# A change to a kernel

A Trainium2 kernel in raw Bass. Each change is traced through the code before it is run; then its result is given, and at the end why.

## The inputs

From the reference program:

~~~python
kernel_name = 'mk_decoder_postln_d2_seqx_r8_69ee01'
~~~

The reference program's inputs, by name, type and shape:

~~~text
x: float32 [32, 128, 128]
ctx_1024: float32 [32, 128, 128]
L0_attn_ln1_g: float32 [128]
L0_attn_ln1_b: float32 [128]
L0_attn_Wqkv: float32 [128, 384]
L0_attn_bqkv: float32 [384]
L0_attn_Wo: float32 [128, 128]
L0_attn_bo: float32 [128]
L0_attn_ln2_g: float32 [128]
L0_attn_ln2_b: float32 [128]
L0_attn_W1: float32 [128, 512]
L0_attn_b1: float32 [512]
L0_attn_W2: float32 [512, 128]
L0_attn_b2: float32 [128]
L0_xattn_W_Q: float32 [16, 128, 8]
L0_xattn_W_K: float32 [16, 128, 8]
L0_xattn_W_V: float32 [16, 128, 8]
L0_xattn_g_w: float32 [128, 128]
L0_xattn_g_b: float32 [128]
L0_xattn_out_w: float32 [128, 128]
L0_xattn_out_b: float32 [128]
L0_ffn_norm1_w: float32 [128]
L0_ffn_norm2_w: float32 [128]
L0_ffn_wq: float32 [128, 128]
L0_ffn_wk: float32 [128, 128]
L0_ffn_wv: float32 [128, 128]
L0_ffn_wo: float32 [128, 128]
L0_ffn_router_w: float32 [128, 8]
L0_ffn_sh_gate: float32 [128, 256]
L0_ffn_sh_up: float32 [128, 256]
L0_ffn_sh_down: float32 [256, 128]
L0_ffn_e_gate: float32 [8, 128, 256]
L0_ffn_e_up: float32 [8, 128, 256]
L0_ffn_e_down: float32 [8, 256, 128]
L1_attn_inW_f: float32 [512, 128]
L1_attn_convW_f: float32 [256, 1, 4]
L1_attn_convB_f: float32 [256]
L1_attn_xpW_f: float32 [40, 256]
L1_attn_dtW_f: float32 [256, 8]
L1_attn_dtB_f: float32 [256]
L1_attn_Alog_f: float32 [256, 16]
L1_attn_Dp_f: float32 [256]
L1_attn_outW_f: float32 [128, 256]
L1_attn_inW_b: float32 [512, 128]
L1_attn_convW_b: float32 [256, 1, 4]
L1_attn_convB_b: float32 [256]
L1_attn_xpW_b: float32 [40, 256]
L1_attn_dtW_b: float32 [256, 8]
L1_attn_dtB_b: float32 [256]
L1_attn_Alog_b: float32 [256, 16]
L1_attn_Dp_b: float32 [256]
L1_attn_outW_b: float32 [128, 256]
L1_xattn_W_Q: float32 [128, 128]
L1_xattn_W_K: float32 [128, 128]
L1_xattn_W_V: float32 [128, 128]
L1_xattn_W_O: float32 [128, 128]
L1_ffn_w_gate: float32 [384, 128]
L1_ffn_w_up: float32 [384, 128]
L1_ffn_w_down: float32 [128, 384]
~~~

## The kernel

This version passes the check below. Parts that the changes do not touch are left out, as marked.

~~~python
from contextlib import ExitStack
import numpy as np
import concourse.bass as bass
from concourse import mybir
ALU = mybir.AluOpType
ACT = mybir.ActivationFunctionType
F32 = mybir.dt.float32
BF16 = mybir.dt.bfloat16
U32 = mybir.dt.uint32
AX_X = mybir.AxisListType.X
B, T, D = 32, 128, 128
G = 4
NG = B // G
GT = G * T
BANK = 512
H, HD = 16, D // 16
# ... lines 17 to 30 left out
    def sb(self, name, shape, dt=F32):
        return self.stack.enter_context(self.nc.sbuf_tensor(f"{self.stage}_{name}", shape, dt))
    def ps(self, name, shape, dt=F32):
        return self.stack.enter_context(self.nc.psum_tensor(f"{self.stage}_{name}", shape, dt))
    def sem(self, name):
        semaphore = self.nc.alloc_semaphore(f"{self.stage}_{name}")
        COUNTED.append(semaphore)
        return semaphore
class Ahead:
# ... lines 40 to 43 left out
    def bring(self, dst, src):
        self.loads.append((dst, src))
    def issue(self, sp):
        for dst, src in self.loads:
# ... lines 48 to 52 left out
class Steps:
    def __init__(self, engine, sem, base=0, per_loop=0):
        self.engine, self.sem, self.base, self.n, self.per_loop = engine, sem, base, 0, per_loop
# ... lines 56 to 58 left out
    def settle(self):
        self.engine.wait_ge(self.sem, self.base + self.n)
# ... lines 61 to 80 left out
def all_rows(vector, n=128):
    return bass.AP(vector.tensor, vector.offset, [[0, n]] + list(vector.ap))
# ... lines 83 to 86 left out
def repeat(ap, n):
    return bass.AP(ap.tensor, ap.offset, [ap.ap[0], [0, n]] + list(ap.ap[1:]))
class Norm:
# ... lines 90 to 127 left out
    def apply_on_scalar(self, nc, act, x, out, n, done):
        act.wait_ge(self.rstd_ready, n + 1)
        nc.scalar.activation(self.minus_mean[:], self.moments[:, :, 0], ACT.Copy, scale=-1.0).then_inc(self.shift_step, 1)
        act.wait_ge(self.shift_step, n * (G + 1) + 1)
        for b in range(G):
            nc.scalar.activation(x[:, b, :], x[:, b, :], ACT.Identity, bias=self.minus_mean[:, b:b + 1]).then_inc(self.shift_step, 1)
        act.wait_ge(self.shift_step, (n + 1) * (G + 1))
        for b in range(G):
            nc.scalar.activation(out(b), x[:, b, :], ACT.Copy, scale=self.rstd[:, b:b + 1]).then_inc(done, 1)
class Parts:
# ... lines 138 to 156 left out
    def put_first(self, nc, slot, qk):
        whole = qk.rearrange("p (n h d) -> p n h d", n=2, d=HD)
        some = lambda n: bn(whole[:, n, 0, 0:1], (HD, H), (0, 3), (1, HD))
        nc.scalar.copy(self.slots(slot, 0, 0, 3, 3), some(0)).then_inc(self.first_ready, 1)
        nc.scalar.copy(self.slots(slot, 1, 0, 1, 3), some(1)).then_inc(self.first_ready, 1)
# ... lines 162 to 171 left out
    def put_second(self, nc, slot):
        nc.scalar.copy(self.slots(slot, 0, 1, 3, 2), self.twice(0)).then_inc(self.second_ready, 1)
        nc.scalar.copy(self.slots(slot, 1, 3, 1, 2), self.twice(1)).then_inc(self.second_ready, 1)
# ... lines 175 to 187 left out
def all_steps(engine, before, step, after=2):
# ... lines 189 to 195 left out
def attention(nc, stage, x_all, y_all, c, p, rope):
    PAIRS, HALF, NS, SLOTS, RING, TOPS = H // 2, 64, 3, 6, 3, 4
    with ExitStack() as stack:
# ... lines 199 to 204 left out
        before = Norm(m, "before", rms=not rope)
# ... lines 206 to 239 left out
        prepared = m.sem("prepared")
        ones_ready = m.sem("ones_ready")
        xn_ready = m.sem("xn_ready")
        filled = [m.sem(f"filled{bank}") for bank in range(2)]
        taken = [m.sem(f"taken{bank}") for bank in range(2)]
# ... lines 245 to 269 left out
        PREPARED = 3
# ... lines 271 to 357 left out
        def _(pe):
            def fill(key, emit):
                bank, n = AT[key]
                if n > 0:
                    pe.wait_ge(taken[bank], n)
                emit(ps_r[:, bank, :]).then_inc(filled[bank], 1)
# ... lines 364 to 370 left out
            def project(name, n, which):
                if which == 0:
                    bank, at = AT[("x", n)]
                    pe.wait_ge(taken[bank], at + 1)
                    if n == 0:
                        pe.wait_ge(loaded, ALL_LOADED)
                fill((name, n), lambda dst: nc.tensor.matmul(dst, w_qk[:, which, :], xnT[:, n % RING, :], start=True, stop=True))
# ... lines 378 to 422 left out
            def values(b):
                slot = b // G % 2
                if b % G == 0:
                    bank, at = AT[("v", b // G)]
                    pe.wait_ge(taken[bank], at + 1)
# ... lines 428 to 444 left out
            def turn_top(b):
                pe.wait_ge(split_ready, b + 1)
                if b == 0:
                    pe.wait_ge(prepared, PREPARED)
# ... lines 449 to 456 left out
            def output(n):
                bank, at = AT[("a", n)]
                pe.wait_ge(taken[bank], at + 1)
# ... lines 460 to 492 left out
        def _(act):
            act.wait_ge(loaded, ALL_LOADED)
            def take(key, emit):
                bank, n = AT[key]
                act.wait_ge(filled[bank], n + 1)
                emit(ps_r[:, bank, :]).then_inc(taken[bank], 1)
            def copy_x(n):
                if n >= RING:
                    bank, at = AT[("v", n - RING)]
                    act.wait_ge(filled[bank], at + 1)
# ... lines 503 to 510 left out
            def split_first(n, which):
                if rope:
                    act.wait_ge(compact_ready[which], n + 1)
                else:
                    bank, at = AT[("qk"[which], n)]
                    act.wait_ge(taken[bank], at + 1)
                if n > 0:
                    act.wait_ge(written[which], 16 * 2 * n)
                nc.scalar.copy(split[:, which, 0, :], compact[:, which, :]).then_inc(first_ready[which], 1)
            def split_second(n, which):
                act.wait_ge(rest_ready[which], n + 1)
                nc.scalar.copy(split[:, which, 1, :], rest[:, which, :]).then_inc(second_ready[which], 1)
            def exponentiate(b, x):
                if x == 0 and b >= 2:
                    act.wait_ge(pv_ready, b - 1)
                for n, r in enumerate((1, 0)):
                    act.wait_ge(e_filled, 4 * b + 2 * x + n + 1)
                    nc.scalar.activation(e[:, b % 2, 2 * x + r, :, :].rearrange("p j t -> p (j t)"), ps_e[:, r, :, :].rearrange("p j t -> p (j t)"),
                                         ACT.Exp, scale=HD ** -0.5).then_inc(e_ready, 1)
            def copy_u(b):
# ... lines 531 to 533 left out
                nc.scalar.copy(attU[:, b % 2, :, :], ps_o[:].rearrange("p (k t) -> p k t", k=NK)).then_inc(attU_ready, 1)
# ... lines 535 to 538 left out
            def write_top(b):
                bank, at = AT[("t", b)]
                act.wait_ge(taken[bank], at + 1)
# ... lines 542 to 570 left out
        def _(pool):
            pool.memset(v_wide[:, :, :, :, HD + 1:QUAD], 0.0).then_inc(prepared, 1)
            pool.memset(v_wide[:, :, :, :, HD], 1.0).then_inc(prepared, 1)
            before.root(nc, pool, c, 0)
            pool.wait_ge(loaded, ALL_LOADED)
            def add_halves(n, which):
                for name in ("qk"[which], "qk"[which] + "r"):
                    bank, at = AT[(name, n)]
                    pool.wait_ge(taken[bank], at + 1)
# ... lines 580 to 586 left out
            def split_top(b):
                pool.wait_ge(top_ready, 4 * b + 4)
                if b >= 2:
                    bank, at = AT[("t", b - 2)]
                    pool.wait_ge(filled[bank], at + 1)
# ... lines 592 to 599 left out
            for s in range(FIRST, LAST + 1):
# ... lines 601 to 612 left out
                if rope and r == 3 and whole(n - LAG_O):
                    g = n - LAG_O
                    bank, at = AT[("o", g)]
                    pool.wait_ge(taken[bank], at + 1)
                    y = y_all[:, g * G:(g + 1) * G, :]
                    nc.gpsimd.tensor_tensor(y, y, repeat(b_o[:], G), ALU.add).then_inc(y_done, 1)
# ... lines 619 to 621 left out
        def _(dve):
            steps = Steps(dve, dve_steps)
            nc.vector.tensor_scalar(minus[:], c.ident[:], -1.0, None, ALU.mult).then_inc(prepared, 1)
            def norm(n, part):
# ... lines 626 to 630 left out
                else:
                    if n > 0:
                        bank, at = AT[("x", n - 1)]
                        dve.wait_ge(filled[bank], at + 1)
# ... lines 635 to 641 left out
            def turn_half(name, n, which, part):
# ... lines 643 to 645 left out
                dve.wait_ge(filled[bank], at + 1)
                lanes = lambda t: t.rearrange("p (g t) -> p g t", g=G)
                dst, table = ((straight, cosT), (turned, sinT))[part]
                nc.vector.scalar_tensor_tensor(out=lanes(dst[:, which, :]), in0=lanes(ps_r[:, bank, :]), scalar=b_qk[:, 2 * which + part:2 * which + part + 1],
                                               in1=repeat(table[:], G), op0=ALU.add, op1=ALU.mult).then_inc(taken[bank], 1)
            def copy_v(n):
# ... lines 652 to 654 left out
                dve.wait_ge(filled[bank], at + 1)
# ... lines 656 to 661 left out
                last.then_inc(taken[bank], 1)
            def divide(b):
                dve.wait_ge(turned_back, b + 1)
                if b >= 2 * G and b % G == 0:
                    bank, at = AT[("a", b // G - 2)]
                    dve.wait_ge(filled[bank], at + 1)
# ... lines 668 to 672 left out
            def add_x(n):
                bank, at = AT[("o", n)]
                dve.wait_ge(filled[bank], at + 1)
                rows = slice(n * G, (n + 1) * G)
                nc.vector.tensor_tensor(y_all[:, rows, :], ps_r[:, bank, :].rearrange("p (g d) -> p g d", g=G), x_all[:, rows, :], ALU.add).then_inc(taken[bank], 1)
# ... lines 678 to 707 left out
            dve.wait_ge(taken[bank], at + 1)
U = 2
def gelu_ffn(nc, stage, x_all, y_all, c, p):
    F = 4 * D
    KF = F // 128
    with ExitStack() as stack:
# ... lines 714 to 717 left out
        before = [Norm(m, f"before{u}") for u in range(U)]
        after = [Norm(m, f"after{u}") for u in range(U)]
# ... lines 720 to 774 left out
        def _(act):
            w.wait(act)
            def copy_turned(i):
                for u in range(U):
                    act.wait_ge(yn_turned, i * U + u + 1)
                    nc.scalar.activation(ynT[:, u, :], ps_a[:, u, :], ACT.Identity, bias=gain[:, 1:2], scale=gain[:, 0:1]).then_inc(ynT_ready, 1)
            def step(i, more):
                for u in range(U):
                    for k in range(KF):
                        act.wait_ge(h_ready, (i * U + u) * KF + k + 1)
                        nc.scalar.activation(hidden[:, u, k, :], ps_h[:, k, :], ACT.Gelu, bias=b1[:, k:k + 1]).then_inc(gelu_ready, 1)
# ... lines 786 to 790 left out
        def _(pool):
# ... lines 792 to 794 left out
            def step(i, more):
# ... lines 796 to 798 left out
                for u in range(U):
# ... lines 800 to 802 left out
                    nc.gpsimd.tensor_tensor(skip[:, u, :, :], skip[:, u, :, :], repeat(b2[:], G), ALU.add).then_inc(skip_ready, 1)
# ... lines 804 to 839 left out
def retention(nc, stage, x_all, ctx_dram, c, p):
    with ExitStack() as stack:
# ... lines 842 to 852 left out
        gate = m.sb("gate", [T, G, D])
# ... lines 854 to 861 left out
        after = Norm(m, "after")
        ps_s = m.ps("ps_s", [T, NJ, NK, T])
        ps_t = m.ps("ps_t", [T, 2, BANK])
# ... lines 865 to 973 left out
        def _(act):
            def step(i, b):
                if exists(i, b + 1):
                    for at, dst in enumerate((parts.qT, parts.kT)):
                        act.wait_ge(turn_filled, (i * G + b + 1) * 2 + at + 1)
                        nc.scalar.copy(dst[:, (b + 1) % 2, :, :], ps_t[:, at, :].bitcast(BF16)).then_inc(turn_taken, 1)
                    act.wait_ge(proj_taken, i * G + b + 2)
                    nc.scalar.activation(gate[:, (b + 1) % G, :], gate_in[:, (b + 1) % 2, :], ACT.Silu).then_inc(gate_ready, 1)
# ... lines 982 to 988 left out
                if exists(i, b - 1):
                    act.wait_ge(pv_ready, i * G + b)
                    nc.scalar.copy(retT[:], ps_o[:, 0, :]).then_inc(retT_ready, 1)
                if exists(i, b - 2) or exists(i, b + 3):
# ... lines 993 to 995 left out
                    nc.scalar.copy(inT[:, a0:a1, :], ps_a[:, a0 * T:a1 * T]).then_inc(turned_copied, 1)
# ... lines 997 to 1116 left out
def moe(nc, stage, x_all, y_all, c, p):
    E, F = 8, 256
    KF = F // 128
    ORDER = [E] + list(range(E))
    with ExitStack() as stack:
# ... lines 1122 to 1128 left out
        before = Norm(m, "before", rms=True)
        after = Norm(m, "after")
# ... lines 1131 to 1143 left out
        at = m.sb("at", [T, G, 2])
# ... lines 1145 to 1149 left out
        W, BLOCK = 3 * 3 * D, 32
# ... lines 1151 to 1262 left out
        def _(act):
            act.wait_ge(loaded, ALL_LOADED)
            def copy_turned(n):
                act.wait_ge(yn_turned, n + 1)
                nc.scalar.activation(ynT[:, n % 2, :], ps_a[:], ACT.Copy, scale=gain[:, 0:1]).then_inc(ynT_ready, 1)
# ... lines 1268 to 1467 left out
LOG1P_PAIRS = ((-2.3216868965700623, 0.43240693515853734), (-1.4247360163770746, 2.7021040781646755), (-0.08225193472242764, 3.257469309635712), (1.009357716033338, 1.1060625663063521))
class Fills:
    def __init__(self, base, bank=0):
        self.base, self.bank, self.n = base, bank, 0
    def next(self):
        self.n += 1
# ... lines 1474 to 1481 stand in the diff
    SLOTS = 4
    H_SLOTS = 8
    AHEAD = 2
    DIAG_AHEAD = 2
    HT = T // 2
    with ExitStack() as stack:
# ... lines 1488 to 1496 stand in the diff
        bc = m.sb("bc", [R + 2 * N, 2, 2, G // 2, T])
        c_rows = nc.dram_tensor(f"{stage}_c_rows", (2, N, 2, G // 2 * T), F32).ap()
        pre = m.sb("pre", [128, DT, GT])
        soft = m.sb("soft", [128, DT, GT])
        poly = m.sb("poly", [128, DT, GT])
        square = c.y_all[:].rearrange("p (k t g) d -> p k t (g d)", k=len(LOG1P_PAIRS), t=DT)
        centre = m.sb("centre", [128, len(LOG1P_PAIRS)])
# ... lines 1504 to 1516 left out
        after = Norm(m, "after")
        ps_b = m.ps("ps_b", [128, 2, 2, C2, G // 2, T])
        ps_y = m.ps("ps_y", [128, 2, GT])
        ps_t = m.ps("ps_t", [128, 2, BANK])
        prepared = m.sem("prepared")
# ... lines 1522 to 1527 stand in the diff
        act_steps = m.sem("act_steps")
        square_ready = m.sem("square_ready")
        silu_ready = m.sem("silu_ready")
# ... lines 1531 to 1540 left out
        g_ready = m.sem("g_ready")
        x_ready = m.sem("x_ready")
        dve_steps = m.sem("dve_steps")
# ... lines 1544 to 1552 stand in the diff
        def fillings(d, s, more):
            head = d == 0 or more
            n = (s == AT_OUT and d == 0)
            return n + head * (2 * (s == AT_BC) + (s in AT_DELTA) + (s in AT_DUT)) + more * ((s == AT_X and d == 0) + (s in AT_CONV) + (s in AT_Z))
        def fillings_before(d, s, more=True):
# ... lines 1558 to 1563 stand in the diff
            def write_rows(d, copied):
                sp.wait_ge(taken, copied)
                sp.dma_start(c_rows[d].rearrange("n o t -> n (o t)"), bc[R + N:R + 2 * N, d, :, :, :].rearrange("n o g t -> n (o g t)")).then_inc(c_written, 16)
            def spread_rows(d, chunk, written=None):
                for o in range(2):
                    if o == 1 and written is not None:
                        sp.wait_ge(c_written, written)
                    sp.dma_start(c_all[:, chunk % SLOTS, o, :, :, :].rearrange("p n g t -> p n (g t)"),
                                 all_rows(c_rows[d, chunk * C2:(chunk + 1) * C2, o, :])).then_inc(c_ready[chunk % SLOTS], 16)
            def group(i, more, first=False):
# ... lines 1574 to 1595 left out
        def _(pe):
            w.wait(pe)
            def fill(f, emit):
                seq, bank = f.next()
                pe.wait_ge(taken, seq + 1)
                emit(ps_t[:, bank, :]).then_inc(filled, 1)
                return seq
            def turn_x(f, n):
                def emit(dst):
                    for b in range(G):
# ... lines 1606 to 1623 stand in the diff
                        last = nc.tensor.matmul(dst[0:R + 2 * N, :], w_bc[:, d, t, :], u[:, d, t, :], start=(t == 0), stop=(t == DT - 1))
                    return last
                fill(f, emit)
            def half_of(src, d, t, at, odd):
                first = (at // 2 * 2 + odd) * T + at % 2 * HT
                return src[:, d, t, first:first + HT]
            def b_columns(f, d):
                def emit(dst):
                    for at in range(G):
                        for t in range(DT):
                            for odd in range(2):
                                last = nc.tensor.matmul(dst[odd * HT:(odd + 1) * HT, at * N:(at + 1) * N], half_of(u, d, t, at, odd), w_bc[:, d, t, R:R + N],
# ... lines 1636 to 1676 left out
            def output(f, n, part):
                bank = (f.bank + f.n) % 2
                if part == 0:
                    pe.wait_ge(g_ready, n * 2 + 2)
                    pe.wait_ge(taken, f.base + f.n + 1)
# ... lines 1682 to 1686 left out
                if part == 1:
                    f.next()
                    nc.tensor.matmul(ps_t[:, bank, :], twice[:], x_all[:, n * G:(n + 1) * G, :], start=False, stop=True, skip_group_check=True).then_inc(filled, 1)
            def copied(f):
                pe.wait_ge(taken, f.base + f.n + ALL_TAKEN)
            def group(i, more, first=False):
                f = Fills(i * PER + PRO, PRO)
                for d in range(2):
                    head = d == 0 or more
                    nd = 1 - d
# ... lines 1697 to 1703 stand in the diff
                            turn_x(f, i + 1)
                        if head:
                            if s == AT_BC:
# ... lines 1707 to 1709 left out
                            for t in range(DT):
                                if s == AT_DELTA[t]:
                                    if t == 0:
                                        copied(f)
                                    delta_in(f, nd, t)
                                if s == AT_DUT[t]:
                                    pe.wait_ge(du_ready, i * 2 + d + 2)
# ... lines 1717 to 1730 stand in the diff
                            output(f, i - 1, s - AT_OUT + 1)
                        if s % DT == 1 and not (first and d == 0 and s < LAG):
                            if s == LAG:
                                if not (first and d == 0):
# ... lines 1735 to 1737 left out
                            sum_states(q - LAG, (s - LAG) % S)
                    if not head:
                        sum_states(i * (2 * S) + d * S + S - DT, S - DT)
                return f
            f = Fills(0)
# ... lines 1743 to 1764 stand in the diff
            copied(f)
            b_rows(0, 0, 0, 0, spare=True)
            assert f.n == PRO
            group(0, True, first=True)
# ... lines 1769 to 1774 left out
        def _(act):
            w.wait(act)
            act.sem_inc(taken, ALL_TAKEN)
            act.wait_ge(prepared, PREPARED)
            def take(f, emit):
                seq, bank = f.next()
                act.wait_ge(filled, seq + 1)
                emit(ps_t[:, bank, :]).then_inc(taken, 1)
            def halve(f):
                take(f, lambda src: nc.scalar.activation(total[:], src.rearrange("p (g d) -> p g d", g=G), ACT.Copy, scale=0.5))
            def finish(n):
                after.apply_on_scalar(nc, act, total, lambda b: x_all[:, n * G + b, :], n, x_ready)
# ... lines 1787 to 1798 stand in the diff
                act.wait_ge(taken, f.base + f.n + ALL_TAKEN)
                nc.scalar.activation(uz[:, d, :, :], xz[:], ACT.Silu).then_inc(silu_ready, 1)
            def copy_bc(f, d):
                take(f, lambda src: nc.scalar.copy(bc[:, d, :, :, :], src[0:R + 2 * N, :].rearrange("n (g o t) -> n o g t", g=G // 2, o=2)))
            def copy_b(f, d):
                take(f, lambda src: nc.scalar.copy(b_col[:, d, :, :], src[:, 0:G * N].rearrange("p (g n) -> p g n", g=G)))
            def copy_du(f, d, t):
                take(f, lambda src: nc.scalar.copy(duT[:, d, t, :, :], src.rearrange("p (g d) -> p g d", g=G)))
            def softplus(f, steps, d, t, n):
# ... lines 1808 to 1810 left out
                if t == DT - 1:
                    act.wait_ge(taken, f.base + f.n + ALL_TAKEN)
# ... lines 1813 to 1817 left out
                    for k in range(len(LOG1P_PAIRS)):
                        nc.scalar.activation(square[:, k, :, :], soft[:], ACT.Square, bias=centre[:, k:k + 1]).then_inc(square_ready, 1)
# ... lines 1820 to 1827 left out
            def group(i, more, first=False):
                f = Fills(i * PER + PRO, PRO)
                steps = Steps(act, act_steps, i * 4 + 2, 4)
                for d in range(2):
                    head = d == 0 or more
                    nd = 1 - d
                    for s in range(S):
# ... lines 1835 to 1840 left out
                        if s == AT_X and d == 0 and more:
                            copy_x(f)
                        if head:
                            if s == AT_SILU:
                                if not (first and d == 0):
                                    act.wait_ge(g_ready, i * 2 + d)
                                silu(f, nd)
                            if s == AT_BC:
                                copy_bc(f, nd)
                                copy_b(f, nd)
                            for t in range(DT):
# ... lines 1852 to 1857 stand in the diff
                                if s == AT_CONV[t]:
                                    copy_u(f, d, t)
                                if s == AT_Z[t]:
# ... lines 1861 to 1863 left out
                        if s == AT_FINISH and d == 0 and not first:
                            finish(i - 1)
                return f
            f = Fills(0)
# ... lines 1868 to 1873 stand in the diff
            copy_bc(f, 0)
            copy_b(f, 0)
            nc.scalar.activation(a_neg[:], a_log[:], ACT.Exp).then_inc(pre_exp, 1)
            steps = Steps(act, act_steps)
            for t in range(DT):
# ... lines 1879 to 1884 stand in the diff
                copy_du(f, 0, t)
            act.wait_ge(delta_ready, 1)
            act.wait_ge(a_ready, 1)
            for q in range(AHEAD):
                exps(q, 0, q, spare=True)
            group(0, True, first=True)
            for i in range(1, NG - 1):
                group(i, True)
            f = group(NG - 1, False)
            halve(f)
            finish(NG - 1)
# ... lines 1896 to 1902 stand in the diff
            flat = lambda t: t.rearrange("p o n g t -> p (o n g t)")
            def spread_b(d, set_chunk):
                chunk = set_chunk % CH
# ... lines 1906 to 1911 left out
            def group(i, more, first=False):
                for d in range(2):
                    head = d == 0 or more
                    for s in range(S):
# ... lines 1916 to 1918 left out
                        if s % DT == 0:
                            ahead = s // DT + DIAG_AHEAD
                            if ahead == CH and head:
                                pool.wait_ge(taken, taken_by(i, fillings_before(d, AT_BC + 1, more)))
# ... lines 1923 to 1931 left out
            pool.wait_ge(prepared, PREPARED)
            pool.wait_ge(taken, 1 + 2 * DT + 2 + ALL_TAKEN)
# ... lines 1934 to 1936 left out
            group(0, True, first=True)
            for i in range(1, NG - 1):
                group(i, True)
            group(NG - 1, False)
            after.root(nc, pool, c, NG - 1)
# ... lines 1942 to 1949 stand in the diff
            dve.sem_inc(prepared, 1)
            for d in range(2):
                for t in range(DT):
                    nc.vector.tensor_scalar(skip_diag[:, d, t, :], halves[:], d_skip[:, d, t:t + 1], None, ALU.mult).then_inc(prepared, 1)
            for k in range(len(LOG1P_PAIRS)):
# ... lines 1955 to 1960 stand in the diff
                    steps.then(nc.vector.scalar_tensor_tensor(out=poly[:], in0=square[:, k, :, :], scalar=LOG1P_PAIRS[k][1], in1=poly[:] if k else soft[:],
                                                              op0=ALU.add, op1=ALU.mult))
                    steps.settle()
# ... lines 1964 to 1971 left out
            def total_of(steps, n, copied):
                dve.wait_ge(taken, copied)
                after.take_moments(nc, steps, total[:])
            def group(i, more, steps, first=False):
                for d in range(2):
                    head = d == 0 or more
                    nd = 1 - d
                    for s in range(S):
                        q = i * (2 * S) + d * S + s
                        dve.wait_ge(b_ready, q + 1)
                        dve.wait_ge(decay_ready, q + 1)
                        if not (first and d == 0 and s < H_SLOTS):
                            dve.wait_ge(y_done, i * S + (d * S + s - H_SLOTS) // DT + 1)
                        row = lambda t: t.rearrange("p o n g t -> p (o n g t)")
                        nc.vector.tensor_tensor_scan(row(h[:, s % H_SLOTS, :, :, :, :]), row(decay[:, s % SLOTS, :, :, :, :]), row(ps_b[:, s % 2, :, :, :, :]), 0.0, ALU.mult, ALU.add).then_inc(h_ready, 1)
                        if s == AT_GATE and not (first and d == 0):
                            gating(nd, i * 2 + d - 1)
                        if head:
                            if s in AT_LOG:
# ... lines 1991 to 2005 stand in the diff
            assert steps.n == FIRST
            for i in range(1, NG - 1):
                steps = Steps(dve, dve_steps, i * per_loop + HEAD + FIRST - per_loop, per_loop)
# ... lines 2009 to 2013 left out
            total_of(steps, NG - 1, taken_by(NG - 1, fillings_before(1, S, False) + 1))
def cross_attention(nc, stage, x_all, ctx_dram, c, p):
# ... lines 2016 to 2021 left out
    with ExitStack() as stack:
# ... lines 2023 to 2029 left out
        xT = m.sb("xT", [D, GT])
# ... lines 2031 to 2040 left out
        after = Norm(m, "after")
        ps_s = m.ps("ps_s", [T, NJ, XK, N2])
        ps_t = m.ps("ps_t", [T, 2, BANK])
# ... lines 2044 to 2048 left out
        filled = m.sem("filled")
        taken = m.sem("taken")
# ... lines 2051 to 2069 left out
        ALL_TAKEN = 2
# ... lines 2071 to 2074 left out
        def _(sp):
# ... lines 2076 to 2078 left out
            for i in range(1, NG):
                sp.wait_ge(filled, (i - 1) * PER + 2)
                sp.dma_start(ctx[:], ctx_dram[:, i * G:(i + 1) * G, :]).then_inc(group_in, 16)
        @block.tensor
        def _(pe):
            def fill(seq, emit):
                pe.wait_ge(taken, seq + 1)
                emit(ps_t[:, seq % 2, :]).then_inc(filled, 1)
# ... lines 2087 to 2096 left out
            def project(i):
                pe.wait_ge(taken, i * PER + 2 + ALL_TAKEN)
                for o, (w, src) in enumerate(((w_q, xT), (w_q, xT), (w_k, ctxT), (w_k, ctxT))):
                    k = o % 2
                    fill(i * PER + 2 + o, lambda dst: nc.tensor.matmul(dst, w[:, k * XD:k * XD + T], src[:], start=True, stop=True))
            def values_in(i):
                if i >= 3:
                    pe.wait_ge(total_ready, i - 2)
                pe.wait_ge(taken, i * PER + 2 + ALL_TAKEN)
# ... lines 2106 to 2109 left out
            def scores(n):
                i, pair = n // PAIRS, n % PAIRS
                if pair == 0:
                    pe.wait_ge(taken, (i + 1) * PER + ALL_TAKEN)
# ... lines 2114 to 2178 left out
        def _(act):
            act.sem_inc(taken, ALL_TAKEN)
            def copy_out(seq, dst):
                act.wait_ge(filled, seq + 1)
                nc.scalar.copy(dst, ps_t[:, seq % 2, :]).then_inc(taken, 1)
            def exp(n):
                act.wait_ge(shifted, n + 1)
                nc.scalar.activation(e[:, n % E_SLOTS, :, :], e[:, n % E_SLOTS, :, :], ACT.Exp, scale=XD ** -0.5).then_inc(exp_ready, 1)
            def copy_attention(n):
                act.wait_ge(values_ready, n + 1)
                nc.scalar.copy(attT[:, n % PAIRS, :], ps_o[:, 0, :]).then_inc(att_ready, 1)
# ... lines 2190 to 2211 left out
        def _(pool):
# ... lines 2213 to 2221 left out
            def weigh(n):
                pool.wait_ge(inv_ready, n + 1)
                nc.gpsimd.tensor_tensor(e[:, n % E_SLOTS, :, :], e[:, n % E_SLOTS, :, :], repeat(inv[:, n % 2, :], XH), ALU.mult).then_inc(att_w_ready, 1)
# ... lines 2225 to 2233 left out
        def _(dve):
            steps = Steps(dve, dve_steps)
            def shift(n):
# ... lines 2237 to 2242 left out
                nc.vector.tensor_tensor(e[:, n % E_SLOTS, :, :], s, repeat(top[:, n % 2, :], XH), ALU.subtract).then_inc(shifted, 1)
# ... lines 2244 to 2267 left out
def quant_ffn(nc, stage, x_all, out_dram, c, p):
    F = 3 * 128
    KF = F // 128
# ... lines 2271 to 2273 left out
    with ExitStack() as stack:
# ... lines 2275 to 2280 left out
        scale = m.sb("scale", [128, 5])
# ... lines 2282 to 2289 left out
        gate = m.sb("gate", [128, NG, KF, GT])
# ... lines 2291 to 2295 left out
        after = [Norm(m, f"after{u}") for u in range(2)]
# ... lines 2297 to 2379 left out
        def _(act):
            act.wait_ge(w_turned, 1)
            nc.scalar.copy(w_T[:], ps_f[:, 0, :, 0:F]).then_inc(wT_ready, 1)
            def copy_x(n):
                act.wait_ge(xq_turned, n + 1)
                nc.scalar.copy(xqT[:, n % 2, :], ps_x[:, n % 2, :]).then_inc(xqT_ready, 1)
            def copy_ff(n):
                for w, dst in ((W_GATE, gate), (W_UP, up)):
                    for k in range(KF):
                        act.wait_ge(ff_ready, n * 2 * KF + w * KF + k + 1)
                        nc.scalar.copy(dst[:, n, k, :], ps_f[:, w, k, :]).then_inc(ff_taken, 1)
            def sigmoid(n):
# ... lines 2392 to 2397 left out
                nc.scalar.activation(s, s, ACT.Identity, bias=magic[:, 0:1], scale=65536.0).then_inc(sig_steps, 1)
                act.wait_ge(sig_steps, 2 * n + 2)
                nc.scalar.activation(s, s, ACT.Identity, bias=magic[:, 1:2]).then_inc(sig_ready, 1)
            def round_up(n):
                nc.scalar.activation(up_of(n), up_of(n), ACT.Identity, bias=magic[:, 0:1], scale=column_of(inv, A_UP)).then_inc(up_shifted, 1)
                act.wait_ge(up_shifted, n + 1)
                nc.scalar.activation(up_of(n), up_of(n), ACT.Identity, bias=magic[:, 1:2]).then_inc(up_ready, 1)
            def round_swish(n):
                nc.scalar.activation(gate_of(n), gate_of(n), ACT.Identity, bias=magic[:, 0:1], scale=inv_swish[:]).then_inc(swish_shifted, 1)
                act.wait_ge(swish_shifted, n + 1)
                nc.scalar.activation(gate_of(n), gate_of(n), ACT.Identity, bias=magic[:, 1:2]).then_inc(swish_rounded, 1)
            def round_hidden(n):
                if n >= 2:
                    act.wait_ge(down_ready, n - 1)
                nc.scalar.activation(hidden_of(n), gate_of(n), ACT.Identity, bias=magic[:, 0:1], scale=column_of(inv, A_OUT)).then_inc(hidden_shifted, 1)
                act.wait_ge(hidden_shifted, n + 1)
                nc.scalar.activation(hidden_of(n), hidden_of(n), ACT.Identity, bias=magic[:, 1:2]).then_inc(hidden_ready, 1)
# ... lines 2415 to 2441 left out
        def _(dve):
# ... lines 2443 to 2448 left out
            def round_x(n):
# ... lines 2450 to 2454 left out
                nc.vector.tensor_scalar(xq[:, n % 2, :, :], xq[:, n % 2, :, :], MAGIC, column_of(scale, A_X), ALU.subtract, ALU.mult).then_inc(xq_ready, 1)
# ... lines 2456 to 2460 left out
            def round_gate(n):
                steps.then(nc.vector.tensor_scalar(gate_of(n), gate_of(n), column_of(inv, A_GATE), MAGIC, ALU.mult, ALU.add))
                steps.settle()
                nc.vector.tensor_scalar(gate_of(n), gate_of(n), MAGIC, column_of(scale, A_GATE), ALU.subtract, ALU.mult).then_inc(gate_ready, 1)
# ... lines 2465 to 2571 left out
def gelu_weights(nc, stack, a):
    p, w, F = "L0_attn_", Ahead(nc, stack, "gelu"), 4 * D
    KF = F // 128
# ... lines 2575 to 2583 left out
def retention_weights(nc, stack, a):
# ... lines 2585 to 2589 left out
    for dst, name in ((w.w_qg[:, 0:D], "W_Q"), (w.w_qg[:, D:2 * D], "g_w"), (w.w_kv[:, 0:D], "W_K"), (w.w_kv[:, D:2 * D], "W_V"), (w.w_o[:], "out_w")):
        w.bring(dst, a[p + name])
    w.bring(w.b_g[:], all_rows(a[p + "g_b"]))
    w.bring(w.b_o[:], all_rows(a[p + "out_b"]))
    for dst, name in ((w.cos, "xpos_cos"), (w.sin, "xpos_sin"), (w.decay, "decay")):
        w.bring(dst[:], a[name])
    w.bring(w.ctx[:], a["ctx_1024"].rearrange("b t d -> t b d")[:, 0:G, :])
# ... lines 2597 to 2603 stand in the diff
    w.w_out = w.m.sb("w_out", [128, 2, DT, D])
# ... lines 2605 to 2611 stand in the diff
        w.bring(w.a_log[:, d, :, :], q("Alog").rearrange("(t q) n -> q t n", q=128))
        w.bring(w.d_skip[:, d, :], q("Dp").rearrange("(t q) -> q t", q=128))
        w.bring(w.w_bc[:, d, :, :], q("xpW").rearrange("(t q) n -> q t n", q=128))
        for r in range(2):
            at = (DT + r) * 128
            w.bring(w.w_in[:, d, at:at + 128].rearrange("p (t j) -> p t j", t=DT),
                    q("inW")[:, DT * 128:].rearrange("p (t r j) -> p t r j", t=DT, r=2)[:, :, r, :])
        for t in range(DT):
            w.bring(w.w_out[t * HT:(t + 1) * HT, d, :, :], q("outW").rearrange("(t r j) n -> t j r n", t=DT, r=2)[t])
# ... lines 2621 to 2655 left out
def tables():
# ... lines 2657 to 2665 left out
    base = (np.arange(0, HD, 2, dtype=f) + f(0.4 * HD)) / f(1.4 * HD)
    power = (np.arange(-(T // 2), T - T // 2, dtype=f) / f(512.0))[:, None]
    scale = (base[None, :] ** power).astype(f)
# ... lines 2669 to 2717 left out
~~~

## The check

Each version is built for the chip and then run in the instruction-level simulator with its race detector on. The run must end, and the outputs must be finite and agree with the reference within bounds. A version can fail by a data race, a semaphore race, a deadlock, NaN or inf, wrong values, a read of memory that it has not written, or a refusal by the build. The simulator fills memory that was never written with NaN and refuses most reads of bytes that still belong to an earlier tile.

## Change 1, to the kernel above

~~~diff
--- before.py
+++ after.py
@@ -1474,8 +1474,6 @@
         return self.base + self.n - 1, (self.bank + self.n - 1) % 2
 def mamba(nc, stage, x_all, c, p):
     DT, N, R, W = 2, 16, D // 16, 4
-    PAD = W - 1
-    TP = T + PAD
     C2 = 2
     CH = N // C2
     S = CH * DT
@@ -1488,9 +1486,9 @@
         m = Mem(nc, stack, stage)
         w = p["weights"]
         w.used_here()
-        w_in, w_tap, b_conv, w_bc, w_dt, b_dt, a_log, d_skip, w_out = w.w_in, w.w_tap, w.b_conv, w.w_bc, w.w_dt, w.b_dt, w.a_log, w.d_skip, w.w_out
+        w_in, w_conv, b_conv, w_bc, w_dt, b_dt, a_log, d_skip, w_out = w.w_in, w.w_conv, w.b_conv, w.w_bc, w.w_dt, w.b_dt, w.a_log, w.d_skip, w.w_out
         a_neg = m.sb("a_neg", [128, 2, DT, N])
-        xT = m.sb("xT", [D, 2, G, TP])
+        xT = m.sb("xT", [D, 2, G, T])
         uz = m.sb("uz", [128, 2, 2 * DT, GT])
         u, sz = uz[:, :, 0:DT, :], uz[:, :, DT:2 * DT, :]
         xz = m.sb("xz", [128, 2 * DT, GT])
@@ -1522,6 +1520,8 @@
         a_ready = m.sem("a_ready")
         filled = m.sem("filled")
         taken = m.sem("taken")
+        u_begun = m.sem("u_begun")
+        tap_done = m.sem("tap_done")
         c_written = m.sem("c_written")
         c_ready = [m.sem(f"c_ready{slot}") for slot in range(SLOTS)]
         pre_exp = m.sem("pre_exp")
@@ -1544,9 +1544,9 @@
         block = stack.enter_context(nc.Block())
         PRO = 15
         PER = 2 * 10 + 2
-        PREPARED = 6 + len(LOG1P_PAIRS) + 2 * DT
+        PREPARED = 3 + len(LOG1P_PAIRS) + 2 * DT
         ALL_TAKEN = 2
-        AT_X, AT_SILU, AT_BC, AT_DELTA, AT_LOG, AT_CONV, AT_Z = 1, 3, 5, (6, 7), (8, 9, 10, 11, 12), (10, 12), (8, 13)
+        AT_X, AT_SILU, AT_BC, AT_DELTA, AT_LOG, AT_CONV, AT_Z = 1, 3, 5, (6, 7), (8, 9, 10, 11, 12), (13, 14), (8, 10)
         AT_DUT = (14, 15)
         AT_GATE, AT_OUT, AT_TOTAL, AT_ROOT, AT_FINISH = 2, 4, 6, 7, 11
         LAG = 3
@@ -1558,6 +1558,8 @@
             return sum(fillings(0, r, more) for r in range(S if d else s)) + sum(fillings(1, r, more) for r in range(s if d else 0))
         def taken_by(i, n):
             return i * PER + (PRO + ALL_TAKEN + n)
+        def conv_bank(d, t):
+            return (PRO + fillings_before(d, AT_CONV[t]) + (AT_CONV[t] in AT_DUT)) % 2
         assert PER == fillings_before(1, S)
         @block.sync
         def _(sp):
@@ -1606,18 +1608,8 @@
                         last = nc.tensor.transpose(dst[:, b * T:(b + 1) * T], x_all[:, n * G + b, :], c.ident[:])
                     return last
                 fill(f, emit)
-            def conv(f, d, t, part):
-                bank = (f.bank + f.n) % 2
-                if part == 0:
-                    pe.wait_ge(taken, f.base + f.n + 1)
-                for k in range(part * W // 2, (part + 1) * W // 2):
-                    last = nc.tensor.matmul(ps_t[:, bank, :], w_tap[:, d, k, t * 128:(t + 1) * 128], xT[:, d, :, k:k + T], start=(k == 0), stop=(k == W - 1))
-                if part == 1:
-                    f.next()
-                    last.then_inc(filled, 1)
-            def gate(f, d, t):
-                at = (DT + t) * 128
-                fill(f, lambda dst: nc.tensor.matmul(dst, w_in[:, d, at:at + 128], xT[:, d, :, PAD:TP], start=True, stop=True))
+            def project(f, d, at):
+                fill(f, lambda dst: nc.tensor.matmul(dst, w_in[:, d, at * 128:(at + 1) * 128], xT[:, d, :, :], start=True, stop=True))
             def bc_dt(f, d):
                 def emit(dst):
                     for t in range(DT):
@@ -1697,7 +1689,9 @@
                     for s in range(S):
                         q = i * (2 * S) + d * S + s
                         if s + 1 < S or head:
-                            if s + 1 == S or (s == 0 and not (first and d == 0)):
+                            if s + 1 == S:
+                                pe.wait_ge(taken, taken_by(i, fillings_before(d, AT_DUT[0], more) + 1))
+                            if s == 0 and not (first and d == 0):
                                 copied(f)
                             b_rows(q + 1, d if s + 1 < S else nd, (s + 1) % S, (s + 1) % 2, spare=first and d == 0 and s == 0)
                         if s == AT_X and d == 0 and more:
@@ -1717,14 +1711,10 @@
                                     turn_du(f, nd, t)
                         if more:
                             for t in range(DT):
-                                if s == AT_CONV[t] - 1:
-                                    if t == 0 and d == 0:
-                                        pe.wait_ge(taken, taken_by(i, fillings_before(0, AT_X + 1)))
-                                    conv(f, d, t, 0)
                                 if s == AT_CONV[t]:
-                                    conv(f, d, t, 1)
+                                    project(f, d, t)
                                 if s == AT_Z[t]:
-                                    gate(f, d, t)
+                                    project(f, d, DT + t)
                         if d == 0 and first and s == AT_OUT:
                             fill(f, lambda dst: nc.tensor.matmul(dst, c.ident[:], repeat(c.ident[:], G), start=True, stop=True))
                         elif d == 0 and not first and s in (AT_OUT - 1, AT_OUT):
@@ -1743,22 +1733,16 @@
             turn_x(f, 0)
             pe.wait_ge(prepared, PREPARED)
             copied(f)
-            for t in range(DT):
-                conv(f, 0, t, 0)
-                conv(f, 0, t, 1)
-            for t in range(DT):
-                gate(f, 0, t)
+            for at in range(2 * DT):
+                project(f, 0, at)
             pe.wait_ge(silu_ready, 1)
             bc_dt(f, 0)
             b_columns(f, 0)
             copied(f)
             for t in range(DT):
                 delta_in(f, 0, t)
-            for t in range(DT):
-                conv(f, 1, t, 0)
-                conv(f, 1, t, 1)
-            for t in range(DT):
-                gate(f, 1, t)
+            for at in range(2 * DT):
+                project(f, 1, at)
             pe.wait_ge(du_ready, 1)
             for t in range(DT):
                 turn_du(f, 0, t)
@@ -1787,12 +1771,16 @@
             def copy_x(f):
                 def emit(src):
                     src = src.rearrange("p (g t) -> p g t", g=G)
-                    nc.scalar.copy(xT[:, 0, :, PAD:TP], src)
+                    nc.scalar.copy(xT[:, 0, :, :], src)
                     back = bn(src[:, 0, T - 1:T], (T, G), (-1, T))
-                    return nc.scalar.copy(xT[:, 1, :, PAD:TP], back)
+                    return nc.scalar.copy(xT[:, 1, :, :], back)
                 take(f, emit)
             def copy_u(f, d, t):
-                take(f, lambda src: nc.scalar.activation(xz[:, t, :], src, ACT.Identity, bias=b_conv[:, d, t:t + 1]))
+                seq, bank = f.next()
+                act.wait_ge(filled, seq + 1)
+                nc.scalar.activation(xz[:, t, :], ps_t[:, bank, :], ACT.Identity, bias=b_conv[:, d, t:t + 1], scale=w_conv[:, d, t, W - 1:W]).then_inc(u_begun, 1)
+            def taps_added(f):
+                act.wait_ge(taken, f.base + f.n + ALL_TAKEN)
             def copy_z(f, d, t):
                 take(f, lambda src: nc.scalar.copy(xz[:, DT + t, :], src))
             def silu(f, d):
@@ -1852,6 +1840,8 @@
                                 if s == AT_DELTA[t]:
                                     softplus(f, steps, nd, t, i * 2 + d + 1)
                                 if s == AT_DUT[t]:
+                                    if more:
+                                        taps_added(f)
                                     copy_du(f, nd, t)
                         if more:
                             for t in range(DT):
@@ -1868,6 +1858,7 @@
             copy_x(f)
             for t in range(DT):
                 copy_u(f, 0, t)
+            taps_added(f)
             for t in range(DT):
                 copy_z(f, 0, t)
             silu(f, 0)
@@ -1879,6 +1870,7 @@
                 softplus(f, steps, 0, t, None)
             for t in range(DT):
                 copy_u(f, 1, t)
+            taps_added(f)
             for t in range(DT):
                 copy_z(f, 1, t)
             for t in range(DT):
@@ -1896,7 +1888,6 @@
             act.wait_ge(x_ready, NG * G)
         @block.gpsimd
         def _(pool):
-            pool.memset(xT[:, :, :, 0:PAD], 0.0).then_inc(prepared, 1)
             for slot in range(SLOTS):
                 last = pool.memset(decay[:, slot, :, :, :, 0], 0.0)
             last.then_inc(prepared, 1)
@@ -1942,8 +1933,6 @@
         @block.vector
         def _(dve):
             w.wait(dve)
-            for d in range(2):
-                nc.vector.tensor_tensor(w_tap[:, d, :, :], w_tap[:, d, :, :], repeat(w_in[:, d, 0:DT * 128], W), ALU.mult).then_inc(prepared, 1)
             nc.vector.tensor_tensor(halves[:], c.ident[:, 0:HT], c.ident[:, HT:T], ALU.add).then_inc(halves_made, 1)
             nc.vector.tensor_scalar(twice[:], c.ident[:], 2.0, None, ALU.mult).then_inc(prepared, 1)
             dve.wait_ge(halves_made, 1)
@@ -1955,6 +1944,15 @@
                 nc.vector.memset(centre[:, k:k + 1], LOG1P_PAIRS[k][0]).then_inc(prepared, 1)
             dve.wait_ge(pre_exp, 1)
             nc.vector.tensor_scalar(a_neg[:], a_neg[:], -1.0, None, ALU.mult).then_inc(a_ready, 1)
+            def taps(d, t, n, bank):
+                dve.wait_ge(u_begun, n + 1)
+                z = ps_t[:, bank, :].rearrange("p (g t) -> p g t", g=G)
+                sum_so_far = xz[:, t, :].rearrange("p (g t) -> p g t", g=G)
+                for k in range(1, W):
+                    if k > 1:
+                        dve.wait_ge(tap_done, n * (W - 2) + k - 1)
+                    nc.vector.scalar_tensor_tensor(out=sum_so_far[:, :, k:T], in0=z[:, :, 0:T - k], scalar=w_conv[:, d, t, W - 1 - k:W - k], in1=sum_so_far[:, :, k:T],
+                                                   op0=ALU.mult, op1=ALU.add).then_inc(tap_done if k < W - 1 else taken, 1)
             def log1p(steps, n, part):
                 for k in ((0,), (1,), (2,), (3,), ())[part]:
                     dve.wait_ge(square_ready, n * len(LOG1P_PAIRS) + k + 1)
@@ -1991,15 +1989,22 @@
                                 log1p(steps, i * 2 + d + 1, s - AT_LOG[0])
                             if s == AT_LOG[-1]:
                                 deltas(nd)
+                        if more and s in AT_CONV:
+                            t = AT_CONV.index(s)
+                            taps(d, t, 2 * DT + i * 2 * DT + d * DT + t, conv_bank(d, t))
                         if d == 0 and not first:
                             if s == AT_TOTAL:
                                 total_of(steps, i - 1, taken_by(i, fillings_before(0, AT_OUT + 1, more)))
             HEAD = len(LOG1P_PAIRS)
             FIRST, per_loop = 2 * HEAD, 2 * HEAD + 2 * G
             steps = Steps(dve, dve_steps)
+            for t in range(DT):
+                taps(0, t, t, (1 + t) % 2)
             for part in range(len(AT_LOG)):
                 log1p(steps, 0, part)
             deltas(0)
+            for t in range(DT):
+                taps(1, t, DT + t, (9 + t) % 2)
             assert steps.n == HEAD
             steps = Steps(dve, dve_steps, HEAD)
             group(0, True, steps, first=True)
@@ -2597,7 +2602,7 @@
     return w
 def mamba_weights(nc, stack, a):
     w, DT, N, R, W, HT = Ahead(nc, stack, "mam"), 2, 16, D // 16, 4, T // 2
-    w.w_in, w.w_tap = w.m.sb("w_in", [D, 2, 2 * DT * 128]), w.m.sb("w_tap", [D, 2, W, DT * 128])
+    w.w_in, w.w_conv = w.m.sb("w_in", [D, 2, 2 * DT * 128]), w.m.sb("w_conv", [128, 2, DT, W])
     w.b_conv, w.w_bc = w.m.sb("b_conv", [128, 2, DT]), w.m.sb("w_bc", [128, 2, DT, R + 2 * N])
     w.w_dt, w.b_dt = w.m.sb("w_dt", [R, 2, DT * 128]), w.m.sb("b_dt", [128, 2, DT])
     w.a_log, w.d_skip = w.m.sb("a_log", [128, 2, DT, N]), w.m.sb("d_skip", [128, 2, DT])
@@ -2605,7 +2610,8 @@
     for d, s in enumerate(("f", "b")):
         q = lambda name: a[f"L1_attn_{name}_{s}"]
         w.bring(w.w_in[:, d, 0:DT * 128], q("inW")[:, 0:DT * 128])
-        w.bring(w.w_tap[:, d, :, :], all_rows(q("convW")))
+        for k in range(W):
+            w.bring(w.w_conv[:, d, :, k], q("convW")[k].rearrange("(t q) -> q t", q=128))
         w.bring(w.b_conv[:, d, :], q("convB").rearrange("(t q) -> q t", q=128))
         w.bring(w.w_dt[:, d, :], q("dtW"))
         w.bring(w.b_dt[:, d, :], q("dtB").rearrange("(t q) -> q t", q=128))
~~~

### Trace

1. The diff, hunk by hunk.
   - Constants: `PAD` and `TP` go.
   - Setup: `w_tap` becomes `w_conv`, and `xT` shrinks from `[D, 2, G, T + 3]` to `[D, 2, G, T]`.
   - Semaphores: `u_begun` and `tap_done` are new.
   - Schedule: `PREPARED` goes from 6+… to 3+…. `AT_CONV` becomes (13, 14) and `AT_Z` (8, 10). `conv_bank` is new.
   - PE: `conv` and `gate` become `project`. The `b_rows` wait at `s + 1 == S` changes, and the group and prologue calls follow.
   - Act: `copy_x` writes whole `xT`. `copy_u` increments `u_begun` and no longer `taken`. `taps_added` is new, called in the group and twice in the prologue.
   - Pool: the `xT` pad memset goes.
   - DVE: two `w_tap` multiplies go. `taps` is new, in the group and in the prologue; its last tap increments `taken`.
   - Weights: `w_conv [128, 2, DT, W]` is loaded by one DMA per `k` and direction.

2. Is `PREPARED` still met? The pool's pad memset (1) and the two DVE multiplies (2) are gone, and 6 - 3 = 3. It closes.

3. Who writes the new operands? `w_conv` is filled by `w.bring(w.w_conv[:, d, :, k], ...)` for k = 0..3 and both directions, which covers all 16 columns. Act and DVE both run `w.wait` first. All of `xT` is written by `copy_x` in each direction, so no pad is read. `xz[:, t, :]` is written by `copy_u` before the taps add to it. This closes.

4. Arithmetic of the taps. `copy_u` gives `z * w[3] + bias`. Tap k adds `z[:, :, 0:T - k] * w[3 - k]` into columns k..T-1, within each batch row g. That is the causal convolution with zero padding, applied after the projection instead of folded into the weights. `scalar_tensor_tensor` reads one PSUM tensor and one SBUF tensor, both fp32, and writes `in1` in place, so the PSUM input limit in the Trainium skill's PSUM page is kept.

5. Ordering between taps. With W = 4, `tap_done` rises twice per call. k=2 waits `2n + 1` and k=3 waits `2n + 2`. The Trainium skill's VectorE page warns that the pipeline flush does not make a same-engine read safe; these waits cover it.

6. Banks in the group. With d = 0 and more true, fills come at s = 1 (1), 4 (1), 5 (2), 6, 7, 8, 10, which is 8 before s = 13. conv0 is number 8, du0 9, conv1 10, du1 11. Real banks are (15+8)%2 = 1 and (15+10)%2 = 1. `conv_bank(0, 0)` = 23%2 = 1 and `conv_bank(0, 1)` = (15+9+1)%2 = 1. For d = 1 there are 12 + 6 = 18 before conv0, giving banks 33%2 = 1 and (15+19+1)%2 = 1; the fills are 18 and 20, both bank 1. `PER` = 22 is even, so every i agrees. A middle trip, i = 3, d = 1, t = 0, uses n = 4 + 12 + 2 = 18, and act has issued 4 + 12 + 2 `copy_u` before it. This closes.

7. Does `taken`, now raised by two engines, become ambiguous? In the group, `taps_added(f)` stands before each `copy_du` at s = 14 and 15, so act's next take waits for the DVE increment. In the prologue it stands after each pair of `copy_u`. DVE follows act's earlier takes through `u_begun`. The counts stay in fill order.

8. The changed `b_rows` wait at s = 15, d = 0: `fillings_before(0, 14) + 1` = 10 takes, through du0. The du0 copy into `duT` is within that count, so the rows it reads are likely complete. It closes.

9. The prologue, with real values. Act executes `act.sem_inc(taken, ALL_TAKEN)`, so `taken` = 2. `copy_x` makes it 3. `copy_u(f, 0, 0)` and `copy_u(f, 0, 1)` raise `u_begun` to 2 and leave `taken` at 3. PE can supply those fills: number 1 needs `taken` 2 and number 2 needs 3, and `copied(f)` after `turn_x` needs 1 + 2 = 3. Then `taps_added(f)` with f.n = 3 runs `act.wait_ge(taken, 0 + 3 + 2)`, so act needs 5. The missing two must come from `taps(0, 0, 0, 1)` and `taps(0, 1, 1, 0)` on DVE.

10. Can DVE reach those calls? DVE's stream in program order is: the `prepared` increments, the `centre` memsets, then `dve.wait_ge(pre_exp, 1)`, then the `a_neg` multiply, and only later `for t in range(DT): taps(0, t, t, (1 + t) % 2)`. The `def taps` emits nothing where it stands. So the taps need `pre_exp` >= 1.

11. Who raises `pre_exp`? The printed increment is `nc.scalar.activation(a_neg[:], a_log[:], ACT.Exp).then_inc(pre_exp, 1)` on act. Its place in act's stream is after `copy_x`, both `copy_u`, `taps_added(f)`, both `copy_z`, `silu(f, 0)`, `copy_bc(f, 0)` and `copy_b(f, 0)`. Act is stopped at `taps_added(f)` with `taken` at 3, so the Exp is never issued. DVE is stopped at `pre_exp`, so the two increments never come.

12. Could another engine break the cycle? PE's next fill, number 3, waits `taken` >= 4 and stops too. Pool's prologue waits for `taken` 1 + 4 + 2 + 2 = 9. The other `taken` increments are act's own `take` calls, which follow the blocked wait. Before the change act's `copy_u` raised `taken` itself and reached the Exp without DVE, so the `pre_exp` wait was harmless; the new dependency turns it into a cycle.

13. The second prologue pair. `taps(1, ...)` stands after `deltas(0)`; act issues the softplus work before `copy_u(f, 1, t)`, and PE projects direction 1 before waiting `du_ready`. The body of `deltas` is left out, but this place comes later than the stop and does not alter the finding.

14. Weighing. Banks, counts, tap arithmetic and operand rules hold. The one fault is certain on every schedule: act waits for `taken` 5 before its Exp, and DVE waits for that Exp before the taps that bring `taken` to 5. It is met at the start of the mamba stage, before any wrong value could arise there. The forecast is a deadlock.

Verdict before the run: it deadlocks (chance of passing: 3 in 100).

### Result

The version deadlocked.

~~~text
DeadlockException: Deadlock detected!
simulate(): machine quiescent with 25 timeline(s) still parked — deadlock:
  core 0 I-18528: parked on SemWait { wait: SyncWait { sync_type: semaphore, id: 108, ant_name: Some("mam_taken"), wait_mode: sem_ge_imm, wait_value: Some(8), wait_reg: None }, receive_overhead_ns: 0 }
  core 0 I-18970: parked on SemWait { wait: SyncWait { sync_type: semaphore, id: 108, ant_name: Some("mam_taken"), wait_mode: sem_ge_imm, wait_value: Some(4), wait_reg: None }, receive_overhead_ns: 29 }
  core 0 I-23993: parked on SemWait { wait: SyncWait { sync_type: semaphore, id: 108, ant_name: Some("mam_taken"), wait_mode: sem_ge_imm, wait_value: Some(5), wait_reg: None }, receive_overhead_ns: 4 }
  core 0 I-25485: parked on SemWait { wait: SyncWait { sync_type: semaphore, id: 108, ant_name: Some("mam_taken"), wait_mode: sem_ge_imm, wait_value: Some(9), wait_reg: None }, receive_overhead_ns: 35 }
  core 0 I-26332: parked on SemWait { wait: SyncWait { sync_type: semaphore, id: 116, ant_name: Some("mam_pre_exp"), wait_mode: sem_ge_imm, wait_value: Some(1), wait_reg: None }, receive_overhead_ns: 7 }
[cut]
~~~

## Trying a fix

Steps 9 to 12 found it: act I-23993 waits `mam_taken` 5, DVE I-26332 `mam_pre_exp` 1; the waits for 4 and 9 match PE and Pool. The message is cut. DVE must run `taps(0, ...)` before waiting for the Exp; moving that wait leaves act's order alone.

~~~diff
--- before.py
+++ after.py
@@ -1943,6 +1943,4 @@
             for k in range(len(LOG1P_PAIRS)):
                 nc.vector.memset(centre[:, k:k + 1], LOG1P_PAIRS[k][0]).then_inc(prepared, 1)
-            dve.wait_ge(pre_exp, 1)
-            nc.vector.tensor_scalar(a_neg[:], a_neg[:], -1.0, None, ALU.mult).then_inc(a_ready, 1)
             def taps(d, t, n, bank):
                 dve.wait_ge(u_begun, n + 1)
@@ -2001,4 +1999,6 @@
             for t in range(DT):
                 taps(0, t, t, (1 + t) % 2)
+            dve.wait_ge(pre_exp, 1)
+            nc.vector.tensor_scalar(a_neg[:], a_neg[:], -1.0, None, ALU.mult).then_inc(a_ready, 1)
             for part in range(len(AT_LOG)):
                 log1p(steps, 0, part)
~~~

The first taps then need only `u_begun`, so `taken` reaches 5, act goes on to the Exp, and `a_ready` still rises before act waits for it. No count or space changes. The second pair follows `deltas(0)`, which likely needs nothing behind `taps_added`. The remaining risk is a fault that the early stop hid, in the left-out waits or the shared `taken` count; a pass is likely. Chance of passing: 85 in 100.

The patched version passed the check.

The run confirms in the simulator, not on a chip, that the patch cures the deadlock. It adds no wait and keeps the whole change. The `a_neg` multiply now stands behind the first taps, but its Exp already stood behind `taps_added(f)`. "DVE must run `taps(0, ...)` before waiting for the Exp" is too strong: issuing the Exp before `taps_added(f)` would also break the cycle. The forecast guessed at `deltas`, whose body is left out.

## Why change 1 failed

Two in-order streams deadlock when each one's wait stands before the increment that the other needs. Here this is read from the program order of ScalarE and VectorE. Before the change `copy_u` went through `take` and raised `taken` itself, and the `prepared` increments that ScalarE needed from VectorE stood ahead of the `pre_exp` wait. A chip would hang too, since the Trainium skill's page on debugging hangs names unsatisfiable semaphore waits as a cause; this was not run.

The trace in hindsight. Steps 9 to 11 decide the case and hold. Step 12's "without DVE" is loose: ScalarE and PE also waited for `prepared`, which VectorE raises in part, but those increments precede the `pre_exp` wait.

Step 8 leaned on `b_rows` and step 13 on `deltas`, both with bodies left out. The patched version leaves the `b_rows` wait and the lines of banks, tap order and the second prologue pair unchanged, and its pass settles those doubts for the simulator.

To carry over. When an increment of a semaphore moves to another engine, walk that engine's whole stream before the new increment, prologue included. Check that none of its waits depends, directly or through a third engine, on work that an engine issues only after its own wait for that increment.
